# A change to a kernel

A Trainium2 kernel in raw Bass. Each change is traced through the code before it is run; then its result is given, and at the end why.

## The inputs

From the reference program:

~~~python
kernel_name = 'mk_gnn_resnorm_d2_gnn_r8_c1e341'
~~~

The reference program's inputs, by name, type and shape:

~~~text
x: float32 [6250, 256]
src: int32 [106250]
dst: int32 [106250]
edge_type_16: int32 [106250]
L0_gnn_relvectors: float32 [16, 256]
L0_gnn_w_ih: float32 [768, 256]
L0_gnn_w_hh: float32 [768, 256]
L0_gnn_b_ih: float32 [768]
L0_gnn_b_hh: float32 [768]
L1_gnn_W: float32 [256, 256]
~~~

## The kernel

This version passes the check below. Parts that the changes do not touch are left out, as marked.

~~~python
from contextlib import ExitStack
import concourse.bass as bass
from concourse import mybir
F32, BF16, F16, I32 = mybir.dt.float32, mybir.dt.bfloat16, mybir.dt.float16, mybir.dt.int32
ALU, ACT = mybir.AluOpType, mybir.ActivationFunctionType
AX_X = mybir.AxisListType.X
N, D, E, R = 6250, 256, 106250, 16
P = 128
NT = -(-N // P)
LAST = N - (NT - 1) * P
B = NT + 1
LAST_PARTS = ((0, LAST // 16 * 16), (LAST // 16 * 16, LAST))
# ... lines 13 to 28 left out
FG = 7
FILLS = 5
OWN_FIRST = {28: (0, 5), 30: (5, 5), 32: (10, 5), 34: (15, 4)}
U = 4
TURN = (4, 5, 7)
FIRST = 2 * U
BLOCKS_EACH = 4
G3 = 3 * D
CH = 4
G = C // CH
H1 = 4
S1 = 4
RING1 = 8
NG1 = G // H1
J1 = NG1 + NT - 1
SUB = 16
RND = C // SUB
PB = 8
NB = G // PB
LOOPED = NB // U * U
THIRDS = NB // U
ROOTS = (16, 32, 44)
PUTS = ((0, 7), (7, 7), (14, 7), (21, 7), (28, 7), (35, 9))
BANKS1 = (0, 1, 3, 4)
IO = max(J, G)
WIN = NG + U
OWN_A = 19
OWN_B = 2 + -(-(NT - 1 - OWN_A) // FG)
W8 = 2 * U
COUNTING = 41
CLOSE = FIRST + COUNTING
PLACE = CLOSE + 2
PLAN = PLACE + 1
PERMUTE = PLACE + 8
# ... lines 63 to 69 stand in the diff
EPS = 1e-5
assert NG1 + NT - 1 == J1 and PUTS[-1][0] + PUTS[-1][1] == ROOTS[-1] and S == S1 == U and NB - THIRDS * U == 2 and WIN + 3 * U + 4 * W8 == J and BATCHES + 2 == NB and WIN % U == 0 and (J1 - (3 * THIRDS + 2) * U) % (5 * U) == 0 and not any(t % U for t in ROOTS) and NT % 2 == 1 and NT % FG == 0 and NG % (2 * S) == 0 and NG1 // S1 % 4 == 1 and C % (2 * SC) == 0 and J % U == 0 and J1 % U == 0
assert C * P >= E and C % (S * H) == 0 and RND % U == 0 and SUB % CH == 0 and NG1 % S1 == 0 and CH * NG1 % RING1 == 0 and RING1 * H1 <= S * H and RING1 * D * H1 <= S * H * RS and G % PB == 0
assert WIN >= NG + U and B * SUB <= 1024 and FIRST + 2 * (NT - 1) + 1 < WIN
assert PLACE + RND - 1 < PLACE + SPLIT_LAG + RND - 4 < WIN and FIRST % 2 == 0 and RND % 4 == 0 and QUAD == 2 * PB
class Count:
    def __init__(self, sem):
        self.sem, self.base, self.k = sem, 0, 0
    def value(self):
        return self.base + self.k
    def add(self, ins):
        ins.then_inc(self.sem, 1)
        self.k += 1
    def enter(self, i, per):
        self.first, self.per = self.value(), per
        self.base, self.k = i * per + self.first, 0
    def leave(self, trips):
        assert self.k == self.per, self.k
        self.base, self.k = self.first + trips * self.per, 0
def build(nc, x, src, dst, etype, rel, w_ih, w_hh, b_ih, b_hh, w1, out, table0, gdram, xpd):
    ctx = ExitStack()
    with ctx:
        def sb(name, shape, dt=F32):
            return ctx.enter_context(nc.sbuf_tensor(name, shape, dt))
        def sem(name):
            return ctx.enter_context(nc.semaphore(name))
        ps = ctx.enter_context(nc.psum_tensor("ps", [P, 8, 512], F32))
        iota = sb("iota", [P, IO])
        iota_p = sb("iota_p", [P, CH])
        ones_16 = sb("ones_16", [P, P], F16)
        ident = sb("ident", [P, P])
        ones = sb("ones", [P, P])
        zero_bf = sb("zero_bf", [P, P], BF16)
        sums1 = sb("sums1", [P, B * D])
# ... lines 104 to 133 left out
        before = early(P)
# ... lines 135 to 152 left out
                if len(shape) == 3:
                    view = view.rearrange("p (a b c) -> p a b c", a=shape[0], b=shape[1])
                return view
            return part
        wnat = again(end_a - 2 * C, end_a)(2 * G3 // P // 2, D), again(begin_b, begin_b + SUB * P)(2 * G3 // P // 2 + 2, D)
        first = again(begin_b + SUB * P, end_b)
        rowset = first(8, B)
        base, col, colrep, past = first(B), first(2), first(P), first(J)
        node_t, grp_t, grp_m = first(J), first(J), first(J)
        limits, begun = first(B), first(KC, B)
        cut = dump.rearrange("p a b -> p (a b)")[:, 0:KC * B].rearrange("p (k b) -> p k b", b=B)
        wide = again(end_a, end_a + KC * P)(KC, P)
        second = again(0, 3 * C)
        degc = second(2, SUB // 2 * B)
        tot = second(CH, SUB // CH, B)
        base1 = second(CH, SUB // CH, B)
        third = again(3 * C, 4 * C)
        t1, e1, st1, z1 = (third(CH, B) for _ in range(4))
        planned = again(0, 3 * C)
        g0, g1, cum, off, dif, sq = (planned(CH, B) for _ in range(6))
        past1 = planned(CH, J1)
        colrep1 = planned(CH, P)
        deg_half, deg_sq, deg_root = (planned(NT) for _ in range(3))
        planned = again(begin_b, begin_b + SUB * P // 2)
        node_t1 = planned(CH * J1)
        grp1 = planned(CH * J1)
        def perm_set(hots, buckets):
            return hots(PB, P, dt=F16), buckets(PB, G, dt=F16), hots(PB, P, dt=F16), hots(PB, P, dt=F16)
        free = again(begin_b, begin_b + SUB * P)
        hots_a, hots_c = again(0, 3 * C), again(3 * C, end_a)
        perm0 = [perm_set(hots_a, hots_a), perm_set(free, again(end_a - C, end_a)), perm_set(hots_c, hots_c)]
        seen = free(2, SUB // 2 * B, dt=F16)
        floor4 = free(CH, QUAD)
        xp = again(end_a, end_a + 2 * C)(2, G3)
# ... lines 187 to 193 stand in the diff
        yc, g_out, tA = beside(U, D), beside(2, D), beside(2, D)
        beside = again(end_b, end_b + 2 * W0 + D)
        red, redT = beside(2, W0), beside(D)
        cnT = again(taken[0], B * D)(P)[0:R, :]
        stage_i = sb("stage_i", [P, 2, SC], I32)
        stage_v = sb("stage_v", [P, 2, SC, 2])
        a32 = sb("a32", [P, C])
        b32 = sb("b32", [P, C])
        m16 = sb("m16", [P, C], F16)
        n16 = sb("n16", [P, C], F16)
        n_end = sb("n_end", [P, CH])
        m_end = sb("m_end", [P, CH])
        marks_n = sb("marks_n", [P, 2, G], F16)
        marks_m = sb("marks_m", [P, P], F16)
        col1 = sb("col1", [P, 3, CH])
        upto1 = sb("upto1", [P, CH])
        counts = sb("counts", [P, 1, B])
        flag = sb("flag", [P, 1])
        flag_i = sb("flag_i", [P, 1], I32)
        limit_p, below, share_p = sb("limit_p", [P, 1]), sb("below", [P, 1]), sb("share_p", [P, 1])
        deg_rs = sb("deg_rs", [P, NT])
        rows = sb("rows", [P, (S * H + 1) * RS - R])
        plain = KC * P
        dst_c, next_c, src_c, typ_c = (
            rows[:, a * plain:(a + 1) * plain].bitcast(I32).rearrange("p (k s) -> p k s", k=KC) for a in range(4))
        chunk = rows[:, 4 * plain:6 * plain].rearrange("p (k s w) -> p k s w", k=KC, w=2)
        pay0 = rows[:, 6 * plain:6 * plain + 2 * C].rearrange("p (c w) -> p c w", w=2)
        brow = a32[0:1, 0:G3], b32[0:1, 0:G3]
        node_p = sb("node_p", [P, J + 2])
        upto = sb("upto", [P, 1])
        steps_i = sb("steps_i", [65, CH * J1 * 2 + 8], I32)
        steps_v = (steps_i[0:1, 0:(J + 2) * 5], steps_i[32:33, :])
        steps0 = steps_v[0].rearrange("p (j w) -> p j w", w=5)
        steps1 = steps_v[1].rearrange("p (j w) -> p j w", w=2)
# ... lines 228 to 241 left out
        bias = sb("bias", [P, 4 * D])
# ... lines 243 to 262 left out
        perm1 = [(words16(flat[:, 0:places], PB, P), words16(flat[:, places:places + columns], PB, G),
                  [joint[:, k, :] for k in range(PB)]),
                 (late(PB, P, dt=F16), words16(bias[:, 0:columns], PB, G), [spare[k // 2][:, k % 2, :] for k in range(PB)])]
# ... lines 266 to 276 left out
        s_dst_in, s_src_in, s_planes = sem("s_dst_in"), sem("s_src_in"), sem("s_planes")
        s_order, s_keys, s_cuts, s_cuts_mm = sem("s_order"), sem("s_keys"), sem("s_cuts"), sem("s_cuts_mm")
        s_w = sem("s_w")
        s_v = sem("s_v")
        s_sort = sem("s_sort")
        s_ones = sem("s_ones")
        s_wtr, s_wcp, s_bias_mm, s_bias = sem("s_wtr"), sem("s_wcp"), sem("s_bias_mm"), sem("s_bias")
        s_flag_in, s_flag_mm, s_flag = sem("s_flag_in"), sem("s_flag_mm"), sem("s_flag")
        s_pos, s_stage = sem("s_pos"), sem("s_stage")
        s_cnt_un, s_cnt_un_mm = sem("s_cnt_un"), sem("s_cnt_un_mm")
        s_tidx, s_tix, s_sums0 = sem("s_tidx"), sem("s_tix"), sem("s_sums0")
        s_slot = [sem(f"s_slot_{k}") for k in range(SC)]
        s_deg_oh, s_deg_mm, s_own = sem("s_deg_oh"), sem("s_deg_mm"), per_layer("s_own")
        s_before, s_degc, s_tot, s_seen = sem("s_before"), sem("s_degc"), sem("s_tot"), sem("s_seen")
        s_o2, s_run, s_prod, s_part = sem("s_o2"), sem("s_run"), sem("s_prod"), sem("s_part")
        s_pm, s_pv, s_pp, s_ext = sem("s_pm"), sem("s_pv"), sem("s_pp"), sem("s_ext")
        s_node_rd = sem("s_node_rd")
        s_marks, s_marks_mm = sem("s_marks"), sem("s_marks_mm")
        s_grp, s_free = map(per_layer, ("s_grp", "s_free"))
        s_upto, s_upto_mm = sem("s_upto"), sem("s_upto_mm")
        s_chunk, s_past, s_plan_mm, s_plan_rd = sem("s_chunk"), sem("s_past"), sem("s_plan_mm"), sem("s_plan_rd")
        s_exp = sem("s_exp")
        s_rows = [sem(f"s_rows{k}") for k in range(S * H)]
        s_ids, s_oh, s_mm, s_acc = map(per_layer, ("s_ids", "s_oh", "s_mm", "s_acc"))
        s_go = sem("s_go")
        s_vgo = sem("s_vgo")
        s_x, s_xps, s_gx, s_gst, s_ost = per_layer("s_xin"), per_layer("s_xps"), per_layer("s_gx"), per_layer("s_gst"), sem("s_ost")
        s_xtr, s_xT, s_xp, s_xpv = sem("s_xtr"), sem("s_xT"), sem("s_xp"), sem("s_xpv")
        s_shift, s_od = sem("s_shift"), sem("s_od")
        s_redc, s_cn, s_cnT, s_rt, s_redT = (sem(n) for n in ("s_redc", "s_cn", "s_cnT", "s_rt", "s_redT"))
        s_gi, s_sum_rz, s_sum_n, s_rz, s_t2, s_n = (sem(n) for n in ("s_gi", "s_sum_rz", "s_sum_n", "s_rz", "s_t2", "s_n"))
        s_y, s_ve, s_yc, s_ct, s_ycT = (sem(n) for n in ("s_y", "s_ve", "s_yc", "s_ct", "s_ycT"))
        s_whole = sem("s_whole")
        s_rd, s_h, s_gev, s_x1, s_o = (sem(n) for n in ("s_rd", "s_h", "s_gev", "s_x1", "s_o"))
        def counted(j):
# ... lines 312 to 317 stand in the diff
        def weight_tiles():
            for a in range(2):
                for k in range(G3 // P):
                    for c in range(2):
                        yield wT[:, a, c, k * P:(k + 1) * P]
            for k in range(2):
                for c in range(2):
                    yield w1T[:, c, k * P:(k + 1) * P]
        def whole_chunks(engine, t, a, first, done):
            engine.dma_start(t[:, 0:KC - 1, :], a[first:first + (KC - 1) * P * P].rearrange("(k p s) -> p k s", p=P, s=P)
                             ).then_inc(done, 16)
        def last_chunk(engine, t, a, first, done):
            r, at = FULL - (KC - 1) * P, (KC - 1) * P * P + first
            engine.dma_start(t[0:r, KC - 1, :], a[at:at + r * P].rearrange("(p s) -> p s", s=P)).then_inc(done, 16)
            engine.dma_start(t[r:r + 1, KC - 1, 0:REST - first], a[FULL * P + first:E].rearrange("(p s) -> p s", p=1)
                             ).then_inc(done, 16)
        block = ctx.enter_context(nc.Block())
        @block.sync
        def _(sp):
            whole_chunks(sp, dst_c, dst, 0, s_dst_in)
            whole_chunks(sp, next_c, dst, 1, s_dst_in)
            sp.wait_ge(s_pad, 4)
            last_chunk(sp, dst_c, dst, 0, s_dst_in)
            last_chunk(sp, next_c, dst, 1, s_dst_in)
            for a, w in enumerate((w_ih, w_hh)):
                sp.dma_start(wnat[a][:, 0:G3 // P], w.rearrange("(k p) d -> p k d", p=P)).then_inc(s_w, 16)
            sp.dma_start(wnat[1][:, G3 // P:G3 // P + 2], w1.rearrange("(k p) d -> p k d", p=P)).then_inc(s_w, 16)
            sp.dma_start(rel_s[:, :], rel).then_inc(s_w, 16)
            for a, b in enumerate((b_ih, b_hh)):
                sp.dma_start(brow[a], b.rearrange("(a n) -> a n", a=1)).then_inc(s_w, 16)
            sp.wait_ge(s_pad, 7)
            for t, a in ((dst_i, dst), (src_i, src), (typ_i, etype)):
                for p, z in ((0, SPLIT), (SPLIT, REAL_P)):
                    sp.dma_start(t[p:z, :], a[p * C:z * C].rearrange("(p c) -> p c", c=C)).then_inc(s_edges, 16)
# ... lines 352 to 363 left out
            def groups(n, table, count, ring, h, steps):
                ahead = ring // 2
                sp.wait_ge(s_plan_rd, n + 1)
                for i in range(count // ring - 1):
                    for s in range(ring):
                        released(n, table, i * ring + s, steps)
                        sp.sem_inc(s_free[n], 1)
                        arrived(n, i + (s + ahead) // ring, (s + ahead) % ring, h)
                for s in range(ahead, ring):
# ... lines 373 to 375 left out
            for k in range(2):
                stored = sp.value_load(need[0:1, k:k + 1], min_val=16, max_val=(NT + 1 - k) // 2 * 16)
                sp.wait_ge(s_gst[k], stored)
# ... lines 379 to 396 left out
        def _(pool):
# ... lines 398 to 416 left out
            Q.memset(sums0[:, 0:NT // 2 * W0], 0.0).then_inc(s_sums0, 1)
            def scatter():
# ... lines 419 to 423 left out
                def issue(i, p, ahead=True):
                    pool.wait_ge(s_stage, i * 2 + 2)
                    for half in (range(H), range(H, SC)):
# ... lines 427 to 430 left out
                        if half[0] and ahead:
# ... lines 432 to 461 left out
            def issue(n, source, ring, h, stride, known, i, p, ahead=True, base=0):
                pool.wait_ge(s_ids[n], i + 1)
                for s in range(ring):
                    pool.wait_ge(s_free[n], i * ring + (s + 1))
                    pool.sem_inc(s_go, 1)
                    if ahead and s == ring - 1:
# ... lines 468 to 486 left out
            for g in range(CH):
                a = g * turns
                stage(1, S1 * H1, s_tix, a, a % 4)
                if g == 1:
                    for k in range(2):
                        pool.wait_ge(s_gst[k], (NT + 1 - k) // 2 * 16)
# ... lines 493 to 497 left out
        def _(dve):
# ... lines 499 to 508 left out
            def rounded(out_ap, in_ap, shift, scale):
                step(V.tensor_scalar(out_ap, in_ap, shift, scale, ALU.add, ALU.mult))
# ... lines 511 to 708 left out
            def add_x_part(t, k):
                dve.wait_ge(s_xp, t + 1)
                V.tensor_tensor(xp[:, k, 0:2 * D], ps[:, 3, :], bias[:, 0:2 * D], ALU.add).then_inc(s_xpv, 1)
                V.scalar_tensor_tensor(xp[:, k, 2 * D:G3], ps[:, 2, 0:D], 0.5, bias[:, 3 * D:4 * D],
# ... lines 713 to 808 left out
                step(V.scalar_tensor_tensor(m_end[0:NT, :], n_end[0:NT, :], -float(P), col1[0:NT, 2, :],
                                            ALU.mult, ALU.add))
                for g in range(CH):
                    note(V.tensor_scalar(n_end[0:NT, g:g + 1], n_end[0:NT, g:g + 1], float(g * G), None, ALU.subtract))
            def plan_nodes():
                dve.wait_ge(s_plan_mm, 2)
                note(V.tensor_copy(node_t1, ps[:, 7, 0:CH * J1]))
                note(V.tensor_scalar(node_p1[:, 0:CH * J1], ps[:, 7, 0:CH * J1], float(P), None, ALU.mult))
                settle()
                dve.sem_inc(s_node_rd, 1)
            def plan_groups():
                dve.wait_ge(s_plan_mm, 3)
                for g in range(CH):
                    part = slice(g * J1, (g + 1) * J1)
                    step(V.scalar_tensor_tensor(grp1[:, part], ps[:, 7, part], float(g * NG1), iota[:, 0:J1],
                                                ALU.add, ALU.add))
                    step(V.tensor_scalar(grp1[:, part], grp1[:, part], float(g * NG1 + NG1 - 1), None, ALU.min))
                    step(V.tensor_scalar(past1[0:NG1, g, :], grp1[0:NG1, part], iota_p[0:NG1, g:g + 1], None, ALU.is_le))
                step(V.reduce_sum(upto1[0:NG1, :], past1[0:NG1], axis=AX_X))
                dve.sem_inc(s_upto, 1)
                note(V.tensor_scalar(steps1[:, 0:CH * J1, 0], grp1[32:33, :], 1.0, None, ALU.add))
                note(V.scalar_tensor_tensor(steps1[:, 0:CH * J1, 1], node_t1[32:33, :], float(D), grp1[32:33, :],
                                            ALU.mult, ALU.add))
            def plan_releases():
                dve.wait_ge(s_upto_mm, 2)
                for g in range(CH):
                    part = slice(g * NG1, (g + 1) * NG1)
                    note(V.tensor_scalar(free1_i[:, part], ps[64:65, 7, part], float(g * J1), None, ALU.add))
                settle()
                dve.sem_inc(s_plan_rd, 1)
            def offset_hots(q):
                dve.wait_ge(s_pp, q + 1)
                one_hot(set_of(q)[0], m16[:, bass.ds(q * PB, PB)], PB, P).then_inc(s_pm, 1)
            def bucket_hots(q):
# ... lines 843 to 849 stand in the diff
                        dve.wait_ge(s_pp, at + 1)
                        one_hot(slot[0], m16[:, bass.ds(at * PB, PB)], PB, P).then_inc(s_pm, 1)
                        one_hot(slot[1], n16[:, bass.ds(at * PB, PB)], PB, G).then_inc(s_pm, 1)
                return task
            def mark(g):
                if g:
                    dve.wait_ge(s_marks_mm, g)
                note(V.tensor_scalar(marks_n[0:NT, 0, :], iota[0:NT, 0:G], n_end[0:NT, g:g + 1], None, ALU.is_gt))
                note(V.tensor_scalar(marks_n[0:NT, 1, :], iota[0:NT, 0:G], n_end[0:NT, g:g + 1], None, ALU.is_equal))
                step(V.tensor_scalar(marks_m[0:NT, :], iota[0:NT, 0:P], m_end[0:NT, g:g + 1], None, ALU.is_ge))
                dve.sem_inc(s_marks, 1)
            def extract(g, scratch):
                part = slice(g * G, (g + 1) * G)
                hb, lo = scratch[:, 0:G], scratch[:, G:2 * G]
                dve.wait_ge(s_pp, (g + 1) * NB + 2)
                dve.wait_ge(s_marks_mm, g + 1)
                bank = 2 if g else 5
                step(V.tensor_scalar(hb, ps[:, 7, G:2 * G], -(P - 1) / 2, 1.0 / P, ALU.add, ALU.mult))
                step(V.tensor_scalar(hb, hb, MAGIC, None, ALU.add))
                step(V.tensor_scalar(hb, hb, MAGIC, None, ALU.subtract))
                step(V.scalar_tensor_tensor(lo, hb, -float(P), ps[:, 7, G:2 * G], ALU.mult, ALU.add))
                note(V.scalar_tensor_tensor(tkey[:, part], ps[:, bank, 0:G], float(P), lo, ALU.mult, ALU.add))
                step(V.scalar_tensor_tensor(hb, ps[:, 7, 0:G], 8.0, hb, ALU.mult, ALU.add))
                step(V.tensor_copy(tidx[:, part], hb))
                dve.sem_inc(s_ext, 1)
                dve.sem_inc(s_tix, G // (S1 * H1))
            def gates(t, k):
                dve.wait_ge(s_gi, t + 1)
                dve.wait_ge(s_gx[k], (t - k) * 16 + (64 if t == NT - 1 else 32))
                V.tensor_tensor(gate[:, k, :], ps[:, 3, :], xpl[:, k, 0:2 * D], ALU.add).then_inc(s_sum_rz, 1)
                V.tensor_tensor(tA[:, k, :], ps[:, 4, 0:D], bias[:, 2 * D:3 * D], ALU.add).then_inc(s_sum_n, 1)
            def candidate(t, k):
                dve.wait_ge(s_rz, t + 1)
                step(V.scalar_tensor_tensor(nn, gate[:, k, 0:D], 1.0, xpl[:, k, 2 * D:G3], ALU.add, ALU.mult))
                dve.wait_ge(s_sum_n, t + 2)
                V.tensor_tensor(tA[:, k, :], tA[:, k, :], nn, ALU.add).then_inc(s_t2, 1)
            def blend(t, k, m):
                dve.wait_ge(s_n, t + 1)
                if not isinstance(t, int) or t:
                    dve.wait_ge(s_yc, t)
                step(V.tensor_tensor(dy, xt[:, k, :], nn, ALU.subtract))
                step(V.scalar_tensor_tensor(dy, gate[:, k, D:2 * D], 1.0, dy, ALU.subtract, ALU.mult))
                V.scalar_tensor_tensor(dy, dy, 0.25, xt[:, k, :], ALU.mult, ALU.add).then_inc(s_y, 1)
                dve.wait_ge(s_y, t + 1)
                step(V.bn_stats(st, dy))
                dve.sem_inc(s_vgo, 1)
                V.bn_aggr(mv[:, m, :], st).then_inc(s_ve, 1)
            def node_roots(t, m, tiles):
                dve.wait_ge(s_ve, t + tiles)
                part = slice(0, tiles)
                note(V.tensor_scalar(var4[:, part], mv[:, m:m + tiles, 1], EPS / 4, None, ALU.add))
                step(V.tensor_scalar(half4[:, part], mv[:, m:m + tiles, 1], EPS / 4, 0.5, ALU.add, ALU.mult))
# ... lines 902 to 904 left out
            def node_beside(t, u, tiles, now=None, more=True, last=False):
                j = t + WIN
                at = sums_at(j) if last else hots(j + 2, (u + 2) % U, tiles, lambda: sums_at(j))
                tiles = tiles_of(j + 3) if more else None
# ... lines 909 to 911 left out
                blend(t, u % 2, u % U)
# ... lines 913 to 998 left out
            dve.wait_ge(s_sums0, 1)
# ... lines 1000 to 1044 left out
                if r >= SPLIT_LAG and (r - SPLIT_LAG) % 4 == 0 and r < SPLIT_LAG + RND:
                    split_places((r - SPLIT_LAG) // 4)
                if j == WIN - 2:
                    chunk_columns()
                if j >= PERMUTE:
                    q = (j - PERMUTE) // 2
                    if (j - PERMUTE) % 2 == 0 and q < BATCHES:
                        offset_hots(q)
                    elif (j - PERMUTE) % 2:
                        bucket_hots(q)
                x_part(j)
            walk(FIRST, CLOSE, counting_step)
            walk(CLOSE, PLACE, closing_step)
            walk(PLACE, WIN, placing_step)
            mark(0)
            dve.wait_ge(s_pp, BATCHES + 2)
            gates(0, 0)
            tiles = tiles_of(WIN + 2)
            for u in range(U):
                tiles = node_beside(u, u, tiles, BATCHES + u if u < 2 else None, u < U - 1)
            for i in range(4):
                tiles = tiles_of(i * W8 + (WIN + U + 2))
                if i == 0:
                    extract(0, sums1[:, 0:2 * G])
                for u in range(W8):
                    tiles = node_beside(i * W8 + (U + u), u, tiles, None, u < W8 - 1)
            tiles = tiles_of(WIN + U + 4 * W8 + 2)
            for u in range(2 * U):
                tiles = node_beside(U + 4 * W8 + u, u, tiles, None, u < 2 * U - 3, u > 2 * U - 3)
            for t in range(J - WIN, NT):
                candidate(t, t % 2)
                if t == J - WIN:
                    walk_second(None, None)
                if t < NT - 1:
                    gates(t + 1, (t + 1) % 2)
# ... lines 1080 to 1093 stand in the diff
                if g == CH - 1:
                    walk_second(at, at + NG1)
                    walk_second(at + NG1, at + NG1 + 2)
                    for a, z in zip((0,) + ROOTS, ROOTS):
                        walk_second(at + NG1 + 2 + a, at + NG1 + 2 + z, done=a)
                        final_roots(a, z)
                    walk_second(at + NG1 + 2 + ROOTS[-1], at + J1, done=ROOTS[-1])
                    break
                if g == 0:
                    walk_second(at, at + 3 * U, permute_in(1, 0, perm1, 3, U))
                    dve.wait_ge(s_own[1], OWN_B * 16)
                    walk_second(at + 3 * U, at + THIRDS * 3 * U, permute_in(1, U, perm1, 3, U))
                else:
                    walk_second(at, at + THIRDS * 3 * U, permute_in(g + 1, 0, perm1, 3, U))
                at += THIRDS * 3 * U
                walk_second(at, at + U, permute_in(g + 1, THIRDS * U, perm1, 2, 2))
                mark(g + 1)
                walk_second(at + U, at + 2 * U)
                extract(g + 1, scratch1)
                walk_second(at + 2 * U, (g + 1) * J1)
            for t in range(NT - 3, NT):
                whole(t)
                spread(t, t % U)
                moments(t % U)
                if t == NT - 2:
                    collect(t - U + 1, U)
            collect(NT - 1, 1)
            final_roots(ROOTS[-1], NT)
            for t in range(ROOTS[-1], NT):
                part = sums1[:, t * D:(t + 1) * D]
                V.tensor_scalar(part, part, rs_all[:, t:t + 1], mean_all[:, t:t + 1], ALU.mult,
                                ALU.add).then_inc(s_od, 1)
        @block.scalar
        def _(act):
            A = nc.scalar
# ... lines 1129 to 1136 left out
            A.copy(src_f, src_c).then_inc(s_planes, 1)
            A.copy(typ_f, typ_c).then_inc(s_planes, 1)
            for w, (dest, bank) in enumerate(((tkey, 6), (ttyp, 2))):
                act.wait_ge(s_exp, w + 2)
                for c, (a, z) in enumerate(((0, 512), (512, C))):
                    A.copy(dest[:, a:z], ps[:, bank + c, 0:z - a]).then_inc(s_keys, 1)
            at = 0
            for dest in weight_tiles():
                act.wait_ge(s_wtr, at + 1)
                A.copy(dest, ps[:, TURN[at % len(TURN)], 0:P]).then_inc(s_wcp, 1)
                at += 1
            for m, (bank, first, size) in enumerate(((4, 0, 2 * D), (5, 2 * D, D), (7, 3 * D, D))):
                act.wait_ge(s_bias_mm, m + 1)
                A.activation(bias[:, first:first + size], ps[:, bank, 0:size], ACT.Identity,
                             scale=0.5 if m == 2 else 1.0).then_inc(s_bias, 1)
            def load_x(t, k, rws):
                act.dma_start(xt[0:rws, k, :], x[bass.ds(t * P, rws), :]).then_inc(s_x[k], 16)
            def copy_x(t):
# ... lines 1155 to 1157 left out
                A.copy(xT, ps[:, 2, D:2 * D]).then_inc(s_xT, 1)
# ... lines 1159 to 1165 left out
            def half_places(r):
                act.wait_ge(s_prod, r + 1)
                for q in range(SUB // 2):
                    column = (CH // 2 + q // (SUB // CH)) * G + q % (SUB // CH)
                    A.activation(dump[:, q, :], prod[:, 1, q * B:(q + 1) * B], ACT.Identity,
                                 accum_out=pos[:, bass.ds(r * (SUB // CH) + column, 1)]).then_inc(s_part, 1)
            def scaled(at, w):
                bufs = set_of(at)
                act.wait_ge(s_pm, at * 2 + 1)
                for k in range(PB):
                    A.activation(bufs[2 + w][:, k, :], bufs[0][:, k, :], ACT.Identity,
                                 scale=(a32, b32)[w][:, bass.ds(at * PB + k, 1)]).then_inc(s_pv, 1)
# ... lines 1178 to 1194 left out
                    scaled((j - PERMUTE) // 2, (j - PERMUTE) % 2)
                if odd and t < NT:
                    store_x(t, t % 2, P if t < NT - 1 else LAST)
            def values(at, slot):
                act.wait_ge(s_pm, at * 2 + 2)
                for w, numbers in enumerate((a32, b32)):
                    for k in range(PB):
                        A.activation(slot[2][k][:, w * G:(w + 1) * G], slot[1][:, k, :], ACT.Identity,
                                     scale=numbers[:, bass.ds(at * PB + k, 1)]).then_inc(s_pv, 1)
            def bring(t, k):
                if not isinstance(t, int) or t > 1:
                    act.wait_ge(s_rt, t - 1)
                    act.wait_ge(s_acc[0], t + (NG + 2))
                A.copy(red[:, k, :], sums0[:, bass.ds(t * W0, W0)]).then_inc(s_redc, 1)
            def counts_over(t):
                act.wait_ge(s_cn, t + 1)
                A.copy(cnT, ps[0:R, 2, D:D + P]).then_inc(s_cnT, 1)
            def sums_over(t):
                act.wait_ge(s_rt, t + 1)
                if not isinstance(t, int) or t:
                    act.wait_ge(s_gi, t)
                A.copy(redT, ps[:, 2, 0:D]).then_inc(s_redT, 1)
            def open_gates(t, k):
                act.wait_ge(s_sum_rz, t + 2)
                A.activation(gate[:, k, :], gate[:, k, :], ACT.Tanh, scale=0.5).then_inc(s_rz, 1)
            def tanh_of(t, k):
                act.wait_ge(s_t2, t + 1)
                A.activation(nn, tA[:, k, :], ACT.Tanh).then_inc(s_n, 1)
            def load_node(t, k, rws):
                for p, z in ((0, P),) if rws == P else LAST_PARTS:
                    act.dma_start(xpl[p:z, k, :], xpd[t * P + p:t * P + z, :]).then_inc(s_gx[k], 16)
                    act.dma_start(xt[p:z, k, :], x[t * P + p:t * P + z, :]).then_inc(s_gx[k], 16)
            def centre(t, m):
                act.wait_ge(s_ve, t + 1)
# ... lines 1229 to 1235 stand in the diff
                act.wait_ge(s_yc, t + 1)
                if not isinstance(t, int) or t >= 2:
                    act.wait_ge(s_gst[k], (t - k) * 8)
                A.activation(g_out[:, k, :], yc[:, m, :], ACT.Identity,
                             scale=rd[:, bass.ds(t, 1)]).then_inc(s_gev, 1)
                A.activation(sums0[:, bass.ds(t * W0, D)], yc[:, m, :], ACT.Identity,
                             scale=rs[:, bass.ds(t, 1)]).then_inc(s_x1, 1)
                act.wait_ge(s_gev, t + 2)
                act.dma_start(gdram[bass.ds(t * P, rws), :], g_out[0:rws, k, :]).then_inc(s_gst[k], 16)
            def node_beside(t, u, group, now=None, done=True, last=None):
                tanh_of(t, u % 2)
                if last is not None:
                    scaled(last, 1)
                if done:
                    put_g(t - U, u % U, group, P)
                counts_over(t + 2)
                centre(t, u % U)
                load_node(t + 2, u % 2, P)
                if now is not None:
                    scaled(now, 0)
                bring(t + 3, (u + 1) % 2)
                sums_over(t + 2)
                open_gates(t + 1, (u + 1) % 2)
            def own_rows(t, tiles, p, z, done):
                act.dma_start(sums1[p:z, t * D:(t + tiles) * D].rearrange("p (s d) -> p s d", d=D),
                              gdram[t * P + p:t * P + z + (tiles - 1) * P, :].rearrange("(s p) d -> p s d", p=z - p)
                              ).then_inc(done, 16)
            act.wait_ge(s_acc[0], WIN + 2)
            act.wait_ge(s_xp, NT)
            bring(0, 0)
            bring(1, 1)
            counts_over(0)
            sums_over(0)
            counts_over(1)
            sums_over(1)
            bring(2, 0)
            for k in range(2):
                act.wait_ge(s_xps[k], (NT + 1 - k) // 2 * 16 + 16)
            act.wait_ge(s_xtr, NT)
            load_node(0, 0, P)
            load_node(1, 1, P)
            open_gates(0, 0)
            act.wait_ge(s_src_in, 96 + FILLS * 16)
            for u in range(U):
                node_beside(u, u, 0, BATCHES + u if u < 2 else None, False, BATCHES + u - 1 if 0 < u < 3 else None)
            for i in range(4):
                for u in range(W8):
                    t = i * W8 + (U + u)
                    node_beside(t, u, i * 2 + u // U)
                    if t in OWN_FIRST:
                        a, tiles = OWN_FIRST[t]
                        act.wait_ge(s_ext, 1)
                        for k in range(2):
                            act.wait_ge(s_gst[k], (a + tiles + 1 - k) // 2 * 16)
                        own_rows(a, tiles, 0, P, s_own[0])
            for u in range(2 * U):
                node_beside(U + 4 * W8 + u, u, W8 + u // U)
# ... lines 1293 to 1326 stand in the diff
                    act.wait_ge(s_h, t - 1)
                A.copy(sT[:, t % 2, :], ps[:, 2, 0:D]).then_inc(s_ycT, 1)
            turned = 0
            for q, (a, z) in enumerate(zip((0,) + ROOTS, ROOTS)):
                while turned < min(z + 5, NT):
                    sums_turned(turned)
                    turned += 1
                act.wait_ge(s_shift, q + 1)
                for t in range(a, z):
                    if (t - a) % 4 == 3 and turned < NT:
                        sums_turned(turned)
                        turned += 1
                    part = sums1[:, t * D:(t + 1) * D]
                    A.activation(part, part, ACT.Identity, bias=mean_all[:, t:t + 1],
                                 scale=rs_all[:, t:t + 1]).then_inc(s_o, 1)
        @block.tensor
        def _(pe):
            M = nc.tensor
            pe.wait_ge(s_const, 5)
            pe.wait_ge(s_flag_in, 1)
            M.matmul(ps[:, 1, 0:1], ones[:, :], flag[:, 0:1], start=True, stop=True).then_inc(s_flag_mm, 1)
            blocks = [wnat[a][:, k, c * P:(c + 1) * P] for a in range(2) for k in range(G3 // P) for c in range(2)]
            blocks += [wnat[1][:, G3 // P + k, c * P:(c + 1) * P] for k in range(2) for c in range(2)]
            def turn_weights(first, last):
                pe.wait_ge(s_w, 96)
                for at in range(first, last):
                    pe.wait_ge(s_wcp, at + 1)
                    M.transpose(ps[:, TURN[at % len(TURN)], 0:P], blocks[at], ident[:, :]).then_inc(s_wtr, 1)
            def biases():
                pe.wait_ge(s_wcp, len(blocks) + len(TURN))
                one = ones[0:1, :]
                M.matmul(ps[:, 4, :], one, brow[0][:, 0:2 * D], start=True, stop=False)
                M.matmul(ps[:, 4, :], one, brow[1][:, 0:2 * D], start=False, stop=True).then_inc(s_bias_mm, 1)
                M.matmul(ps[:, 5, 0:D], one, brow[0][:, 2 * D:G3], start=True, stop=True).then_inc(s_bias_mm, 1)
                M.matmul(ps[:, 7, 0:D], one, brow[1][:, 2 * D:G3], start=True, stop=True).then_inc(s_bias_mm, 1)
# ... lines 1362 to 1412 left out
            def walk(first, last, beside=None):
                for j in range(first, last):
                    walk_step(0, W0, j, j % U)
                    if beside:
                        beside(j)
            def walk_second(first, last, body, beside=None):
                for i in range((last - first) // body):
                    for u in range(body):
                        walk_step(1, D, i * body + (first + u), u)
                        if beside:
                            beside(i, u)
# ... lines 1424 to 1528 left out
            def joint_batch(at, slot):
                pe.wait_ge(s_pv, at * (2 * PB) + 2 * PB)
                for k in range(PB):
                    last = M.matmul(ps[:, 7, 0:2 * G], slot[0][:, k, :], slot[2][k], start=False, stop=False)
                last.then_inc(s_pp, 1)
# ... lines 1534 to 1544 left out
            def counts_over(t, k):
                pe.wait_ge(s_redc, t + 1)
                if not isinstance(t, int) or t:
                    pe.wait_ge(s_redT, t)
                M.transpose(ps[0:R, 2, D:D + P], red[:, k, D:W0], ident[:, :]).then_inc(s_cn, 1)
            def sums_over(t, k):
                pe.wait_ge(s_cnT, t + 1)
                for c in range(2):
                    M.matmul(ps[:, 2, c * P:c * P + P], red[:, k, c * P:c * P + P], ident[:, :], start=c == 0,
                             stop=False, is_transpose=True)
                for c in range(2):
                    last = M.matmul(ps[:, 2, c * P:c * P + P], rel_s[:, c * P:c * P + P], cnT, start=False,
                                    stop=c == 1)
                last.then_inc(s_rt, 1)
# ... lines 1559 to 1582 left out
            def node_beside(t, u, now=None):
                walk_step(0, W0, t + WIN, u)
                counts_over(t + 2, u % 2)
                inputs(t + 1)
                sums_over(t + 2, u % 2)
# ... lines 1588 to 1603 left out
            counts_over(0, 0)
            sums_over(0, 0)
            counts_over(1, 1)
            inputs(0)
            sums_over(1, 1)
            for u in range(U):
                node_beside(u, u, BATCHES + u - 1 if 0 < u < 3 else None)
            marks(0)
            for i in range(4):
                for u in range(W8):
                    node_beside(i * W8 + (U + u), u)
            for u in range(2 * U):
                node_beside(U + 4 * W8 + u, u)
            pe.wait_ge(s_acc[0], J + 2)
            for t in range(J - WIN, NT):
                if t < NT - 2:
                    counts_over(t + 2, t % 2)
                if t < NT - 1:
                    inputs(t + 1)
                if t < NT - 2:
                    sums_over(t + 2, t % 2)
            for g in range(CH):
                at = g * J1
                if g == CH - 1:
                    walk_second(at, at + NG1, NG1)
                    pe.wait_ge(s_ext, CH)
                    for t in range(NT - 1):
                        walk_step(1, D, at + NG1 + t, t % U)
                        if t:
                            second(t - 1)
                        turn_sums(t)
                    second(NT - 2)
                    turn_sums(NT - 1)
                    second(NT - 1)
                    break
# ... lines 1639 to 1650 stand in the diff
                at += THIRDS * 3 * U
                walk_second(at, at + 2 * U, 2 * U, rest)
                walk_second(at + 2 * U, (g + 1) * J1, (g + 1) * J1 - at - 2 * U)
_INS = ['x', 'src', 'dst', 'edge_type_16', 'L0_gnn_relvectors', 'L0_gnn_w_ih', 'L0_gnn_w_hh', 'L0_gnn_b_ih',
        'L0_gnn_b_hh', 'L1_gnn_W']
def kernel(**inputs):
    import numpy as _np
    import concourse.bacc as _bacc
    from concourse import mybir as _mybir
    from concourse.bass_utils import run_bass_kernel_spmd as _run
    nc = _bacc.Bacc("TRN2", target_bir_lowering=False, num_devices=1)
    arrays, args = {}, []
    for name in _INS:
        a = _np.ascontiguousarray(inputs[name])
        arrays[f"in_{name}_dram"] = a
        args.append(nc.dram_tensor(f"in_{name}_dram", a.shape, _mybir.dt.from_np(a.dtype), kind="ExternalInput").ap())
    f32 = _mybir.dt.float32
    args.append(nc.dram_tensor("out_0_dram", (N, D), f32, kind="ExternalOutput").ap())
    for name, shape in (("table0", (C * P, 2)), ("gdram", (N, D)), ("xpd", (N, G3))):
        args.append(nc.dram_tensor(name, shape, f32, kind="Internal").ap())
    build(nc, *args)
    r = _run(nc, [arrays], core_ids=[0])
    return r.results[0]["out_0_dram"]
~~~

## The check

Each version is built for the chip and then run in the instruction-level simulator with its race detector on. The run must end, and the outputs must be finite and agree with the reference within bounds. A version can fail by a data race, a semaphore race, a deadlock, NaN or inf, wrong values, a read of memory that it has not written, or a refusal by the build. The simulator fills memory that was never written with NaN and refuses most reads of bytes that still belong to an earlier tile.

## Change 1, to the kernel above

~~~diff
--- before.py
+++ after.py
@@ -63,7 +63,7 @@
 BATCHES = (WIN - PERMUTE) // 2
 SPLIT_LAG = 5
 QUAD = SUB // CH * 4
-LAST_ROOTS = ((44, 2), (46, 2), (48, 1))
+LAST_ROOTS = ((44, 2), (46, 3))
 LAST_NODES = {44: (40,), 45: (41,), 46: (42,), 47: (43, 44), 48: (45,), 49: (46, 47, 48)}
 GUESS = 0x5f3759df
 MAGIC = 1.5 * 2.0 ** 23
@@ -187,7 +187,7 @@
         beside = again(end_a, end_b)
         xpl = beside(2, G3)
         nn, dy = beside(D), beside(D)
-        st, mv = beside(6), beside(U, 2)
+        st, mv = beside(6), beside(U + 1, 2)
         var4, half4, sq4, root4 = (beside(U) for _ in range(4))
         beside = again(begin_b, end_b)
         gate = beside(2, 2 * D)
@@ -312,6 +312,8 @@
             return range((j - FIRST) * RND // COUNTING, (j - FIRST + 1) * RND // COUNTING)
         def set_of(q):
             return perm0[2 if q == NB - 1 else q % 2]
+        def moments_at(t):
+            return U if t == NT - 1 else t % U
         def group_of(t):
             return t // U if t < LAST_ROOTS[0][0] else next(
                 LAST_ROOTS[0][0] // U + k for k, (a, n) in enumerate(LAST_ROOTS) if a <= t < a + n)
@@ -843,7 +845,7 @@
                 one_hot(set_of(q)[1], n16[:, bass.ds(q * PB, PB)], PB, G).then_inc(s_pm, 1)
             def permute_in(g, first, bufs, every, per):
                 def task(i, u):
-                    if u % every == 0:
+                    if u % every == every - 1:
                         q = u // every
                         slot = bufs[q % 2]
                         at = i * per + (g * NB + first + q)
@@ -1080,14 +1082,13 @@
                 if t == NT - 2:
                     dve.wait_ge(s_sum_n, NT + 1)
                     dve.sem_inc(s_acc[1], U)
-                blend(t, t % 2, t % U)
+                blend(t, t % 2, moments_at(t))
                 for first, tiles in LAST_ROOTS:
                     if first + tiles - 1 == t:
                         node_roots(first, first % U, tiles)
             settle()
             step(V.memset(sums1[:, (NT - 1) * D:B * D], 0.0))
             dve.sem_inc(s_sums0, 1)
-            dve.wait_ge(s_x1, NT)
             dve.wait_ge(s_own[0], len(OWN_FIRST) * 16)
             for g in range(CH):
                 at = g * J1
@@ -1229,7 +1230,7 @@
                 if not isinstance(t, int) or t >= U:
                     act.wait_ge(s_x1, t - (U - 1))
                     act.wait_ge(s_gev, t - (U - 2))
-                A.activation(yc[:, m, :], dy, ACT.Identity, bias=mv[:, m, 0:1], scale=-1.0).then_inc(s_yc, 1)
+                A.activation(yc[:, m, :], dy, ACT.Identity, bias=mv[:, moments_at(t), 0:1], scale=-1.0).then_inc(s_yc, 1)
             def put_g(t, m, group, rws):
                 k = m % 2
                 act.wait_ge(s_rd, group + 1)
@@ -1293,34 +1294,37 @@
             for t in range(J - WIN, NT):
                 first, *more = LAST_NODES[t]
                 tanh_of(t, t % 2)
+                if t < NT - 2:
+                    counts_over(t + 2)
                 if t < NT - 1:
                     open_gates(t + 1, (t + 1) % 2)
                 if t < NT - 2:
-                    counts_over(t + 2)
-                put_g(first, first % U, group_of(first), P)
-                for d in more:
-                    put_g(d, d % U, group_of(d), P)
+                    sums_over(t + 2)
                 centre(t, t % U)
                 if t < NT - 2:
                     load_node(t + 2, t % 2, P if t < NT - 3 else LAST)
                 if t < NT - 3:
                     bring(t + 3, (t + 1) % 2)
-                if t < NT - 2:
-                    sums_over(t + 2)
+                put_g(first, first % U, group_of(first), P)
+                for d in more:
+                    put_g(d, d % U, group_of(d), P)
             for d in LAST_NODES[NT]:
                 put_g(d, d % U, group_of(d), P if d < NT - 1 else LAST)
-            act.wait_ge(s_x1, NT)
-            act.wait_ge(s_sums0, 2)
-            for k in range(2):
-                act.wait_ge(s_gst[k], (NT + 1 - k) // 2 * 16)
-            for t in range(OWN_A, NT - 1, FG):
-                own_rows(t, min(FG, NT - 1 - t), 0, P, s_own[1])
-            for p, z in LAST_PARTS:
-                own_rows(NT - 1, 1, p, z, s_own[1])
+            def own_later():
+                act.wait_ge(s_x1, NT)
+                act.wait_ge(s_sums0, 2)
+                for k in range(2):
+                    act.wait_ge(s_gst[k], (NT + 1 - k) // 2 * 16)
+                for t in range(OWN_A, NT - 1, FG):
+                    own_rows(t, min(FG, NT - 1 - t), 0, P, s_own[1])
+                for p, z in LAST_PARTS:
+                    own_rows(NT - 1, 1, p, z, s_own[1])
             for g in range(1, CH):
                 for i in range(NB // 2):
                     for p in range(2):
                         values(i * 2 + (g * NB + p), perm1[p])
+                        if g == 1 and i == 0 and p == 0:
+                            own_later()
             def sums_turned(t):
                 act.wait_ge(s_ct, t + 1)
                 if t > 1:
@@ -1639,12 +1643,12 @@
                 ahead = (g + 1) * NB
                 def earlier(i, u):
                     k = i * 3 * U + u
-                    if k > 3 and k % 3 == 1:
-                        joint_batch(ahead + k // 3 - 1, perm1[(k // 3 - 1) % 2])
+                    if k > 5 and k % 3 == 0:
+                        joint_batch(ahead + k // 3 - 2, perm1[k // 3 % 2])
                 def rest(i, u):
-                    if u in (1, 3, 5):
-                        joint_batch(ahead + THIRDS * U + u // 2 - 1, perm1[(u // 2 + 1) % 2])
-                    if u == 6:
+                    if u % 2 == 0:
+                        joint_batch(ahead + THIRDS * U + u // 2 - 2, perm1[u // 2 % 2])
+                    if u == 7:
                         marks(g + 1)
                 begin_chunk(g + 1)
                 walk_second(at, at + THIRDS * 3 * U, 3 * U, earlier)
~~~

### Trace

1. Hunks in order.
 - `LAST_ROOTS` goes from (44,2),(46,2),(48,1) to (44,2),(46,3), so the s_rd groups change.
 - `mv` grows from U to U + 1 rows, and var4 to root4 move 2 floats along.
 - `moments_at` is new: row U for tile NT - 1, otherwise t % U.
 - `permute_in` acts on the last u of each `every`, not the first (s_pp, s_pm, perm1).
 - The Vector tail blends into `moments_at(t)` and loses `dve.wait_ge(s_x1, NT)`.
 - `centre` reads its bias from `mv[:, moments_at(t), 0:1]`.
 - The Scalar tail has `counts_over` and `sums_over` earlier, and `put_g` after `centre`, `load_node` and `bring`. The own-row loads go into `own_later`, called after the first `values`.
 - On TensorE, `earlier`, `rest` and `marks` move to later steps.

2. Constants. N = 6250 gives NT = 49 and LAST = 106. The first assert gives J = WIN + 3U + 4·W8 = WIN + 12 + 32, so J - WIN = 44. The tail covers t = 44..48. `THIRDS` and the batches need C: `counted` scans and the edges E = 106250 over 128 partitions suggest C near 832, but C's own line is left out.

3. Roots and moments: does a group read rows its tiles wrote? `node_roots(first, first % U, tiles)` runs with (44, 0, 2) after blend 45 and (46, 2, 3) after blend 48. The second reads `mv[:, 2:5, 1]`. Blend 46 writes row 2, blend 47 row 3, blend 48 row 4 through `moments_at(48) = U`. `var4[:, 0:3]` fits 4 columns. `centre(48)` reads row 4 and `centre(44)` row 0. `group_of`: 44 and 45 give 11, 46 to 48 give 12. `put_g` waits for s_rd at 13 in the last group, the thirteenth `node_roots` if each adds one; that increment is in left-out lines. The rows agree.

4. Space for `mv`: two more floats, 8 bytes per partition, in a region from end_a to end_b. The region's size is in left-out lines, so no total can be formed; the growth is small.

5. Scalar tail before `centre`, at t = 44. `tanh_of(44)` waits for s_t2 at 45, given by Vector's `candidate(44)`. `counts_over(46)` waits for s_cn at 47, given by TensorE's `counts_over(46, 0)`, which is first in its own tail trip. `open_gates(45)` waits for s_sum_rz at 47, from Vector's `gates(45)`, which needs TensorE's `inputs(45)`; that stands before `sums_over(46)`. `sums_over(46)` on Scalar needs s_rt at 47 and s_gi at 46. Both come from TensorE without anything further from Scalar that the printed lines show, cnT having been copied already. This far the queue moves.

6. Now `centre(44, 0)`. Its lines are `act.wait_ge(s_ve, t + 1)`, then for t >= U `act.wait_ge(s_x1, t - (U - 1))` and `act.wait_ge(s_gev, t - (U - 2))`. With t = 44 these demand s_ve at 45, s_x1 at 41 and s_gev at 42. The s_x1 wait protects `yc[:, 0, :]`, which tile 40 still occupies until `put_g(40)` has read it.

7. How many increments has s_x1 by then? The only printed increment is in `put_g`: `scale=rs[:, bass.ds(t, 1)]).then_inc(s_x1, 1)`, one per tile. Count the calls on Scalar:
 - `for u in range(U)` passes done = False: tiles 0..3, no put.
 - `for i in range(4)`, `for u in range(W8)`: t = 4..35, each with `put_g(t - U, ...)`, so tiles 0..31.
 - `for u in range(2 * U)`: t = 36..43, so tiles 32..39.
 
 That makes 40. The middle trips confirm the order the wait was cut for: inside `node_beside`, `put_g(t - U)` is before `centre(t)`. At t = 20, put 16 brings s_x1 to 17, and `centre(20)` wants 17. It is exact, with no slack.

8. In the tail at t = 44, `LAST_NODES[44]` is (40,). The removed lines had `put_g(40)` before `centre(44, 0)`; it would make s_x1 41. The new lines have `put_g(first, first % U, group_of(first), P)` after `centre`, `load_node` and `bring`. So Scalar waits for 41 while the instruction that would make it 41 is later in Scalar's own stream, which the engine takes in order. Could s_x1 begin one higher through a left-out line? The final `act.wait_ge(s_x1, NT)` wants 49 for 49 puts, which gives base 0. The other wait closes the escape: after `put_g(t)`'s own activation, `act.wait_ge(s_gev, t + 2)` follows t + 1 puts, so s_gev starts one higher. After 40 puts it stands at 41, and `centre(44)` asks for 42. Both waits are short by one.

9. Can another engine free it? Vector finishes blend 44, which needs only s_yc at 44 from `centre(43)`. For t = 45, blend waits for `s_n` at 46 (from `tanh_of(45)`) and s_yc at 45 (from `centre(44)`); neither comes. In fact `candidate(45)` can run off `open_gates(45)`, but nothing on Vector adds to s_x1. TensorE soon stops on Scalar's copies. The hang does not depend on timing.

10. Remaining places, briefly, all behind the hang.
 - `permute_in` with every = 3 makes slots at u = 2, 5, 8, 11. `earlier` takes batch k // 3 - 2 at k = 6, 9, 12, with slot k // 3 % 2. Batch 0 in slot 0 at k = 6, batch 1 in slot 1 at k = 9: parity agrees.
 - `rest`: u = 0, 2, 4, 6 take batches 4·THIRDS - 2 to 4·THIRDS + 1, slots 0, 1, 0, 1. `marks` at u = 7 comes after the last.
 - `own_later` follows the first `values`, whose s_pm comes from Vector's step u = 2, before Vector's wait for `s_own[1]`. The dropped Vector wait on s_x1 leaves that condition to `own_later`'s `act.wait_ge(s_x1, NT)`.
 
 None of them is reached.

11. Weighing. The moments row, group numbers and batch slots agree on the printed lines. The one fault found is `put_g(40)` moved behind `centre(44)`, whose waits s_x1 >= 41 and s_gev >= 42 only that put can satisfy. It is certain on every schedule and is met before any later hunk. The forecast is that the run will stop with Scalar waiting for itself at t = 44, and Vector and TensorE behind it.

Verdict before the run: it deadlocks (chance of passing: 3 in 100).

### Result

The version deadlocked.

~~~text
DeadlockException: Deadlock detected!
simulate(): machine quiescent with 5 timeline(s) still parked — deadlock:
  Core 0: ACT waits for an instruction of its own.
  The program has branches, so an instruction said to be still to come may never run.
  Core 0: ACT is stuck at I-32893 (EventSemaphore, just before kernel.py:1233): s_x1 (Sem252) is 40 and must be >= 41. ACT I-32904 (Activation, kernel.py:1242) would add 1, but comes 8 instructions after this wait, on the same engine; 8 more instructions would add to it.
  Core 0: PL is stuck at I-6246 (EventSemaphore, just before kernel.py:474): s_free1 (Sem167) is 8 and must be >= 9. SP I-2209 (EventSemaphore, just before kernel.py:361) would add 1, but SP is stuck at it; 199 more instructions would add to it.
  Core 0: SP is stuck at I-2209 (EventSemaphore, just before kernel.py:361): s_mm1 (Sem212) is 0 and must be >= 1. PE I-48692 (Matmult, kernel.py:1414) would add 1, but comes 44 instructions after I-48608, where PE is stuck; 399 more instructions would add to it.
  Core 0: DVE is stuck at I-18179 (EventSemaphore, just before kernel.py:881): s_gi (Sem237) is 46 and must be >= 47. PE I-48616 (Matmult, kernel.py:1570) would add 1, but comes 6 instructions after I-48608, where PE is stuck; 2 more instructions would add to it.
  Core 0: PE is stuck at I-48608 (EventSemaphore, just before kernel.py:1553): s_redc (Sem232) is 47 and must be >= 48. ACT I-32899 (TensorCopy, kernel.py:1209) would add 1, but comes 5 instructions after I-32893, where ACT is stuck; 1 more instruction would add to it.
~~~

## Trying a fix

Steps 7 and 8 found it. ACT parks at s_x1 40 of 41, the wait of `centre(44)`, while its own `put_g(40)`, eight instructions on, would supply the increment. PL, SP, DVE and PE stop behind ACT. Only `put_g(first, ...)` has to precede `centre`; the later puts can stay.

~~~diff
--- before.py
+++ after.py
@@ -1301,4 +1301,5 @@
                 if t < NT - 2:
                     sums_over(t + 2)
+                put_g(first, first % U, group_of(first), P)
                 centre(t, t % U)
                 if t < NT - 2:
@@ -1306,5 +1307,4 @@
                 if t < NT - 3:
                     bring(t + 3, (t + 1) % 2)
-                put_g(first, first % U, group_of(first), P)
                 for d in more:
                     put_g(d, d % U, group_of(d), P)
~~~

Trips 44 to 47 now put tiles 40 to 43 before `centre` asks for them, and tile 44 is put at the end of trip 47, before `centre(48)`. Their s_rd groups 10 and 11 are complete by then. No count or space changes. The risk lies in what the hang hid: the dropped Vector wait on s_x1 with perm1 buffers in left-out lines, and the shifted batches. The batch arithmetic agrees, so a pass is likely. Chance of passing: 77 in 100.

The patched version passed the check.

The run confirms that with `put_g(first, ...)` before `centre` the queue moves and the rest of change 1 passes together; no hunk was tested alone, and the patched version was not run on a chip. The patch cures the fault. It gives up the late first put; only tile 44's put in trip 47 stays behind `centre`. In trip 48, `centre(48)` needs no put of tile 45, so that put is ordered early without need.

## Why change 1 failed

The deciding rule, from code and message, is that a wait cannot be met by an increment behind it in its own stream. Before the change `put_g` stood ahead of `centre` in each tail trip, as it does in `node_beside`, so the put of tile t - 4, which reads its row of `yc`, was issued before the wait for it.

A chip would hang too (not run): the Trainium skill's PSUM page calls the ScalarE queue strict FIFO, and its hang guide names unsatisfiable semaphore waits as a cause.

The trace in hindsight. Steps 7 and 8 decided it.

Step 9 is false in "needs only s_yc at 44": `blend` also has `dve.wait_ge(s_n, t + 1)`, so s_n must reach 45. `tanh_of(44)` gives it, so the hang stands. Step 9 also puts Vector's stop too late: in Vector's trip 45 `gates(46)` comes before `blend(45)`, and the message has Vector parked there, so the blend of tile 45 is never reached.

Step 8's "gives base 0" was weak, since a `wait_ge` for 49 also passes from base 1; the printed 40 settles it. The second wait, s_gev at 42, was never reached.

Steps 3 and 4 left the s_rd increment and the region size to left-out lines. Step 10 named no second fault, and the patched version keeps those edits and passes. Its sentence on the dropped Vector wait goes too far: `own_later` holds back the own-row loads, but Vector writes its first `perm1` buffers at u = 2 before that call. Whether those writes need the dropped wait rests on buffer lines left out, and only the pass speaks for them.

To carry over. When a block that increments a semaphore is moved within one engine's stream, count the increments issued before each wait on that semaphore in the same stream, in every trip that the move touches, and add what other engines can still supply.
